# A change to a kernel

A Trainium2 kernel in Tile for eight cores. Each change is traced through the code before it is run; then its result is given, and at the end why.

## The reference

~~~python
import numpy as np
import jax
import jax.numpy as jnp
def _softmax(x, axis=-1):
    return jax.nn.softmax(x, axis=axis)
def _gelu(x):
    return jax.nn.gelu(x, approximate=True)
def _silu(x):
    return jax.nn.silu(x)
def _sigmoid(x):
    return jax.nn.sigmoid(x)
def _layernorm(x, axis=-1, eps=1e-5):
    m = jnp.mean(x, axis=axis, keepdims=True)
    v = jnp.var(x, axis=axis, keepdims=True)
    return (x - m) / jnp.sqrt(v + eps)
def _scatter_add(tgt, idx, src, axis=0):
    return tgt.at[idx].add(src)
def _segment_sum(src, seg, n):
    return jax.ops.segment_sum(src, seg, n)
kernel_name = 'mk_conv_seq_d1_conv_nchw512_abba49'
def setup_float32(seed: int = 0):
    np.random.seed(seed)
    _w = jnp.asarray
    def _rec_inputs():
        import jax
        import jax.numpy as jnp
        _gk = jax.random.key(0)
        x = 7.22e-05 + 1 * jax.random.normal(jax.random.fold_in(_gk, 1), (16, 512, 32, 32), jnp.float32)
        return x
    x = _rec_inputs()
    def _L0_conv_setup():
        import jax, jax.numpy as jnp
        import numpy as np
        import math
        B, C, H, W = (16, 512, 32, 32)
        GROUPS = 32
        EPS = 1e-05
        def group_norm(x, w, b):
            Bx, Cx, Hx, Wx = x.shape
            xg = x.reshape(Bx, GROUPS, Cx // GROUPS, Hx, Wx)
            mean = xg.mean(axis=(2, 3, 4), keepdims=True)
            var = xg.var(axis=(2, 3, 4), keepdims=True)
            xg = (xg - mean) * jax.lax.rsqrt(var + EPS)
            xn = xg.reshape(Bx, Cx, Hx, Wx)
            return xn * w[None, :, None, None] + b[None, :, None, None]
        key = jax.random.key(0)
        ks = jax.random.split(key, 4)
        x = jax.random.normal(ks[0], (B, C, H, W), dtype=jnp.float32)
        gn_w = jnp.ones((C,), dtype=jnp.float32)
        gn_b = jnp.zeros((C,), dtype=jnp.float32)
        qkv_w = jax.random.normal(ks[1], (3 * C, C), dtype=jnp.float32) * (1.0 / math.sqrt(C))
        qkv_b = jnp.zeros((3 * C,), dtype=jnp.float32)
        out_w = jax.random.normal(ks[2], (C, C), dtype=jnp.float32) * (1.0 / math.sqrt(C))
        out_b = jnp.zeros((C,), dtype=jnp.float32)
        return {'x': x, 'gn_w': gn_w, 'gn_b': gn_b, 'qkv_w': qkv_w, 'qkv_b': qkv_b, 'out_w': out_w, 'out_b': out_b}
    _L0_conv_all = _L0_conv_setup()
    _L0_conv_in = {k: v for k, v in _L0_conv_all.items() if k in ('gn_w', 'gn_b', 'qkv_w', 'qkv_b', 'out_w', 'out_b', )}
    del _L0_conv_all
    return {
        "x": x,
        "L0_conv_gn_w": _L0_conv_in["gn_w"],
        "L0_conv_gn_b": _L0_conv_in["gn_b"],
        "L0_conv_qkv_w": _L0_conv_in["qkv_w"],
        "L0_conv_qkv_b": _L0_conv_in["qkv_b"],
        "L0_conv_out_w": _L0_conv_in["out_w"],
        "L0_conv_out_b": _L0_conv_in["out_b"],
    }
def reference_float32(x, L0_conv_gn_w, L0_conv_gn_b, L0_conv_qkv_w, L0_conv_qkv_b, L0_conv_out_w, L0_conv_out_b):
    import jax
    import jax.numpy as jnp
    def _L0_conv_ref(x, gn_w, gn_b, qkv_w, qkv_b, out_w, out_b):
        import jax, jax.numpy as jnp
        import numpy as np
        import math
        B, C, H, W = (16, 512, 32, 32)
        GROUPS = 32
        EPS = 1e-05
        def group_norm(x, w, b):
            Bx, Cx, Hx, Wx = x.shape
            xg = x.reshape(Bx, GROUPS, Cx // GROUPS, Hx, Wx)
            mean = xg.mean(axis=(2, 3, 4), keepdims=True)
            var = xg.var(axis=(2, 3, 4), keepdims=True)
            xg = (xg - mean) * jax.lax.rsqrt(var + EPS)
            xn = xg.reshape(Bx, Cx, Hx, Wx)
            return xn * w[None, :, None, None] + b[None, :, None, None]
        Bx, Cx, Hx, Wx = x.shape
        N = Hx * Wx
        h = group_norm(x, gn_w, gn_b)
        hf = h.reshape(Bx, Cx, N)
        qkv = jnp.einsum('oc,bcn->bon', qkv_w, hf) + qkv_b[None, :, None]
        q, k, v = jnp.split(qkv, 3, axis=1)
        q = q.transpose(0, 2, 1)
        v = v.transpose(0, 2, 1)
        scale = 1.0 / math.sqrt(Cx)
        attn = jnp.einsum('bnc,bcm->bnm', q, k) * scale
        attn = jax.nn.softmax(attn, axis=-1)
        o = jnp.einsum('bnm,bmc->bnc', attn, v)
        o = o.transpose(0, 2, 1)
        o = jnp.einsum('oc,bcn->bon', out_w, o) + out_b[None, :, None]
        return x + o.reshape(Bx, Cx, Hx, Wx)
    def _gn(v, G=32, eps=1e-5):
        B_, C_, H_, W_ = v.shape
        g = v.reshape(B_, G, C_ // G, H_, W_)
        m = jnp.mean(g, axis=(2, 3, 4), keepdims=True)
        s = jnp.var(g, axis=(2, 3, 4), keepdims=True)
        return ((g - m) / jnp.sqrt(s + eps)).reshape(v.shape)
    def _ln_c(v, eps=1e-6):
        m = jnp.mean(v, axis=1, keepdims=True)
        s = jnp.var(v, axis=1, keepdims=True)
        return (v - m) / jnp.sqrt(s + eps)
    def _ln_t(v, eps=1e-5):
        m = jnp.mean(v, axis=-1, keepdims=True)
        s = jnp.var(v, axis=-1, keepdims=True)
        return (v - m) / jnp.sqrt(s + eps)
    def _to_tokens(v):
        B_, C_, H_, W_ = v.shape
        return v.reshape(B_, C_, H_ * W_).transpose(0, 2, 1)
    def _from_tokens(t, like):
        B_, C_, H_, W_ = like.shape
        return t.transpose(0, 2, 1).reshape(B_, C_, H_, W_)
    x = _L0_conv_ref(x, L0_conv_gn_w, L0_conv_gn_b, L0_conv_qkv_w, L0_conv_qkv_b, L0_conv_out_w, L0_conv_out_b)
    return x
_drawn_inputs = setup_float32
def setup_float32(seed=0):
    import zlib
    import numpy as np
    out = dict(_drawn_inputs(seed))
    spreads = {'L0_conv_gn_w': (1.0, 0.6),
     'L0_conv_gn_b': (0.0, 0.1),
     'L0_conv_qkv_b': (0.0, 0.1),
     'L0_conv_out_b': (0.0, 0.1)}
    factors = {}
    for name, (base, spread) in spreads.items():
        noise = np.random.default_rng([zlib.crc32(name.encode()), seed]).standard_normal(out[name].shape)
        drawn = base * np.exp(spread * noise) if base else spread * noise
        out[name] = jnp.asarray(drawn.astype(out[name].dtype))
    for name, factor in factors.items():
        out[name] = (out[name] * factor).astype(out[name].dtype)
    return out
def setup_inputs():
    return {k: jnp.asarray(v).astype(jnp.bfloat16) for k, v in setup_float32(0).items()}
def reference(**inputs):
    out = reference_float32(**{k: v.astype(jnp.float32) for k, v in inputs.items()})
    return jax.tree.map(lambda v: v.astype(jnp.bfloat16), out)
~~~

## The kernel

This version passes the check below.

~~~python
import math
import concourse.bass as bass
import concourse.tile as tile
from concourse import mybir
from concourse.libnrt import get_dma_mask_from_physical, logical_to_physical_core_id
BF = mybir.dt.bfloat16
F32 = mybir.dt.float32
I32 = mybir.dt.int32
ACT = mybir.ActivationFunctionType
ALU = mybir.AluOpType
AX = mybir.AxisListType
ET = mybir.EngineType
P = 128
C = 512
N = 1024
KT = 4
NT = 8
EPS = 1e-5
SCALE = 1.0 / math.sqrt(512.0)
SUM_LO = 1e-18
SUM_HI = 1e18
def input_shard_spec():
    return {"x": (("core_a", "core_b", "hbm"), None, None, None)}
def kernel(tc, ins, outs):
    nc = tc.nc
    x, gn_w, gn_b = ins["x"], ins["L0_conv_gn_w"], ins["L0_conv_gn_b"]
    qkv_w, qkv_b = ins["L0_conv_qkv_w"], ins["L0_conv_qkv_b"]
    out_w, out_b = ins["L0_conv_out_w"], ins["L0_conv_out_b"]
    out = outs[0]
    groups = [list(range(8))]
    out_v = out[:, :, :, :].rearrange("(r t) c h w -> t r c (h w)", t=2)
    mm = nc.tensor.matmul
    rounds = [(0, ct, 0, N) for ct in range(KT)] + [(1, ct, hf * 512, 512) for hf in range(2) for ct in range(KT)]
    with (
        tc.sbuf_pool(name="const", bufs=1) as cp,
        tc.sbuf_pool(name="work", bufs=1) as wp,
        tc.sbuf_pool(name="tmp", bufs=3) as tp,
        tc.sbuf_pool(name="small", bufs=4) as sp,
        tc.psum_pool(name="pS", bufs=4) as ps_s,
        tc.psum_pool(name="pA", bufs=4) as ps_acc,
        tc.tile_pool(name="dram", bufs=1, space=bass.MemoryType.DRAM) as dp,
    ):
        land_d = dp.tile([4, 8, P, N], BF, name="land_d", addr_space="Local")
        land_s = cp.tile([P, 8, 7, 512], BF, name="land_s")
        def land(r, rank):
            return land_d[r, rank] if r < 4 else land_s[:, r - 4, rank - 1, :]
        def acc():
            return ps_acc.tile([P, 512], F32, name="acc")
        def sps():
            return ps_s.tile([P, 512], F32, name="S")
        wq = cp.tile([P, KT, C], BF, name="wq")
        wk = cp.tile([P, KT, C], BF, name="wk")
        wv = cp.tile([P, KT, C], BF, name="wv")
        wo = cp.tile([P, KT, C], BF, name="wo")
        xs = [cp.tile([P, KT, N], BF, name=f"x{b}") for b in range(2)]
        x_d = [x[b].rearrange("(k p) h w -> p k (h w)", p=P) for b in range(2)]
        gw = cp.tile([P, KT], BF, name="gw")
        gb = cp.tile([P, KT], BF, name="gb")
        bq = cp.tile([P, KT], BF, name="bq")
        bv = cp.tile([P, KT], BF, name="bv")
        bo = cp.tile([P, KT], BF, name="bo")
        nc.gpsimd.dma_start(gw[:], gn_w[:].rearrange("(k p) -> p k", p=P))
        nc.gpsimd.dma_start(gb[:], gn_b[:].rearrange("(k p) -> p k", p=P))
        nc.gpsimd.dma_start(bq[:], qkv_b[0:C].rearrange("(k p) -> p k", p=P))
        nc.gpsimd.dma_start(bv[:], qkv_b[2 * C : 3 * C].rearrange("(k p) -> p k", p=P))
        nc.gpsimd.dma_start(bo[:], out_b[:].rearrange("(k p) -> p k", p=P))
        with tc.manual_schedule(engines={ET.SP, ET.Activation}):
            for k in range(KT):
                (nc.sync if k % 2 == 0 else nc.scalar).dma_start(xs[0][:, k, :], x_d[0][:, k, :])
            for k2 in range(2):
                lo, hi = 2 * k2, 2 * k2 + 2
                nc.sync.dma_start(wq[:, lo:hi, :], qkv_w[lo * P : hi * P, :].rearrange("(k p) c -> p k c", p=P))
                nc.scalar.dma_start(wk[:, lo:hi, :], qkv_w[C + lo * P : C + hi * P, :].rearrange("(k p) c -> p k c", p=P))
            nc.sync.dma_start(xs[1][:], x_d[1])
            nc.sync.dma_start(wo[:], out_w[:, :].rearrange("(k p) c -> p k c", p=P))
            nc.sync.dma_start(wv[:], qkv_w[2 * C : 3 * C, :].rearrange("(k p) c -> p k c", p=P))
        ident = cp.tile([P, P], BF, name="ident")
        nc.gpsimd.memset(ident[:], 0.0)
        nc.gpsimd.affine_select(
            out=ident[:], in_=ident[:], compare_op=ALU.not_equal, fill=1.0,
            base=0, pattern=[[-1, P]], channel_multiplier=1,
        )
        ones = cp.tile([P, P], BF, name="ones")
        nc.gpsimd.memset(ones[:], 1.0)
        gavg = cp.tile([P, P], F32, name="gavg")
        nc.gpsimd.memset(gavg[:], 1.0 / 16.0)
        g3 = gavg[:].rearrange("p (g j) -> p g j", j=16)
        nc.gpsimd.affine_select(
            out=g3, in_=g3, compare_op=ALU.is_ge, fill=0.0,
            base=0, pattern=[[-16, 8], [0, 16]], channel_multiplier=1,
        )
        nc.gpsimd.affine_select(
            out=g3, in_=g3, compare_op=ALU.is_ge, fill=0.0,
            base=15, pattern=[[16, 8], [0, 16]], channel_multiplier=-1,
        )
        hs = [cp.tile([P, KT, N], BF, name=f"h{b}") for b in range(2)]
        def gn_stats(b, k):
            st = sp.tile([P, 2, 6], F32, name="bst")
            for i in range(2):
                nc.vector.bn_stats(st[:, i, :], xs[b][:, k, i * 512 : (i + 1) * 512])
            sq = sp.tile([P, 4], F32, name="sq")
            nc.vector.bn_aggr(sq[:, 0:2], st[:].rearrange("p a s -> p (a s)"))
            nc.vector.tensor_tensor(sq[:, 2:3], sq[:, 0:1], sq[:, 0:1], ALU.mult)
            return sq
        def gn_apply(b, k, sq):
            pg = acc()
            mm(pg[:, 0:3], gavg[:], sq[:, 0:3], start=True, stop=True)
            gm = sp.tile([P, 4], F32, name="gm")
            nc.vector.tensor_copy(gm[:, 0:3], pg[:, 0:3])
            var = sp.tile([P, 4], F32, name="var")
            nc.vector.scalar_tensor_tensor(var[:, 0:1], gm[:, 0:1], gm[:, 0:1], gm[:, 2:3], ALU.mult, ALU.subtract)
            nc.vector.scalar_tensor_tensor(var[:, 1:2], gm[:, 1:2], EPS, var[:, 0:1], ALU.add, ALU.subtract)
            nc.scalar.activation(var[:, 2:3], var[:, 1:2], ACT.Ln)
            nc.scalar.activation(var[:, 3:4], var[:, 2:3], ACT.Exp, scale=-0.5)
            ad = sp.tile([P, 2], F32, name="ad")
            nc.vector.tensor_tensor(ad[:, 0:1], var[:, 3:4], gw[:, k : k + 1], ALU.mult)
            nc.vector.scalar_tensor_tensor(ad[:, 1:2], gm[:, 0:1], ad[:, 0:1], gb[:, k : k + 1], ALU.mult, ALU.subtract)
            nc.vector.tensor_scalar(hs[b][:, k, :], xs[b][:, k, :], ad[:, 0:1], ad[:, 1:2], ALU.mult, ALU.subtract)
        msb = cp.tile([P, KT, C], BF, name="msb")
        kb = cp.tile([P, KT], F32, name="kb")
        wot = cp.tile([P, KT, C], BF, name="wot")
        wpt = cp.tile([P, KT, C], BF, name="wpt")
        ob = cp.tile([P, KT], F32, name="ob")
        def prep_m():
            pms = [sps() for _ in range(KT)]
            for k in range(KT):
                for j in range(KT):
                    mm(pms[j][:], wq[:, k, j * P : (j + 1) * P], wk[:, k, :], start=k == 0, stop=k == KT - 1)
            for j in range(KT):
                (nc.scalar.copy if j % 2 else nc.vector.tensor_copy)(msb[:, j, :], pms[j][:])
            pk = acc()
            for j in range(KT):
                for k in range(KT):
                    mm(pk[:, j : j + 1], wk[:, k, j * P : (j + 1) * P], bq[:, k : k + 1], start=k == 0, stop=k == KT - 1)
            nc.vector.tensor_copy(kb[:], pk[:, 0:KT])
        def prep_out():
            for j in range(KT):
                pt = acc()
                for i in range(KT):
                    mm(pt[:, i * P : (i + 1) * P], wo[:, i, j * P : (j + 1) * P], ident[:], start=True, stop=True)
                nc.scalar.copy(wot[:, j, :], pt[:])
            for j in range(KT):
                pm = acc()
                for k in range(KT):
                    mm(pm[:], wv[:, k, j * P : (j + 1) * P], wot[:, k, :], start=k == 0, stop=k == KT - 1)
                nc.scalar.copy(wpt[:, j, :], pm[:])
            pk = acc()
            for j in range(KT):
                for k in range(KT):
                    mm(pk[:, j : j + 1], wot[:, k, j * P : (j + 1) * P], bv[:, k : k + 1], start=k == 0, stop=k == KT - 1)
            nc.vector.tensor_tensor(ob[:], pk[:, 0:KT], bo[:], ALU.add)
        t_t = [wp.tile([P, KT, N], BF, name="t", bufs=2) for b in range(2)]
        v_t = [wp.tile([P, NT, C], BF, name="v") for b in range(2)]
        at_t = [[wp.tile([P, NT, 512], BF, name=f"at{hf}") for hf in range(2)] for b in range(2)]
        rr_t = [[wp.tile([P, 512], F32, name=f"rr{hf}") for hf in range(2)] for b in range(2)]
        def t_proj(b):
            for hf in range(2):
                pts = [acc() for _ in range(KT)]
                order = [(k, j) for k in range(KT) for j in range(KT)] if (b == 0 and hf == 0) else [(k, j) for j in range(KT) for k in range(KT)]
                for k, j in order:
                    mm(pts[j][:], msb[:, k, j * P : (j + 1) * P], hs[b][:, k, hf * 512 : (hf + 1) * 512], start=k == 0, stop=k == KT - 1)
                for j in range(KT):
                    nc.scalar.activation(t_t[b][:, j, hf * 512 : (hf + 1) * 512], pts[j][:], ACT.Identity, bias=kb[:, j : j + 1])
        def v_proj(b):
            for i in range(NT):
                pv = acc()
                for k in range(KT):
                    mm(pv[:], hs[b][:, k, i * P : (i + 1) * P], wpt[:, k, :], start=k == 0, stop=k == KT - 1)
                nc.scalar.copy(v_t[b][:, i, :], pv[:])
        def scores(b, hf):
            at = at_t[b][hf]
            sums = []
            for i in range(NT):
                pS = sps()
                for k in range(KT):
                    mm(pS[:], hs[b][:, k, i * P : (i + 1) * P], t_t[b][:, k, hf * 512 : (hf + 1) * 512], start=k == 0, stop=k == KT - 1)
                nc.scalar.activation(at[:, i, :], pS[:], ACT.Exp, scale=SCALE)
                if i % 2:
                    s = tp.tile([P, 512], BF, name="s1")
                    nc.vector.tensor_tensor(s[:], at[:, i - 1, :], at[:, i, :], ALU.add)
                    sums.append(s)
                if i % 4 == 3:
                    s = tp.tile([P, 512], BF, name="s2")
                    nc.vector.tensor_tensor(s[:], sums[-2][:], sums[-1][:], ALU.add)
                    sums[-2:] = [s]
            s = tp.tile([P, 512], BF, name="s3")
            nc.vector.tensor_tensor(s[:], sums[0][:], sums[1][:], ALU.add)
            return s
        def row_sums(b, hf, s):
            ps = acc()
            mm(ps[:], ones[:], s[:], start=True, stop=True)
            lg = tp.tile([P, 512], F32, name="lg")
            nc.scalar.activation(lg[:], ps[:], ACT.Ln)
            nc.scalar.activation(rr_t[b][hf][:], lg[:], ACT.Exp, scale=-1.0)
        def guard(b, ss):
            nb = 4 * len(ss)
            pf = acc()
            for q, (hf, s) in enumerate(ss):
                for j in range(4):
                    mm(pf[:, q * 4 + j : q * 4 + j + 1], s[:, j * P : (j + 1) * P], ones[:, 0:1], start=True, stop=True)
            c1 = sp.tile([P, 8], F32, name="c1")
            nc.vector.tensor_scalar(c1[:, 0:nb], pf[:, 0:nb], SUM_HI, SUM_LO, ALU.min, ALU.max)
            bad = sp.tile([P, 8], BF, name="bad")
            nc.vector.tensor_tensor(bad[:, 0:nb], c1[:, 0:nb], pf[:, 0:nb], ALU.not_equal)
            return bad, nb
        def guard_count(bad, nb):
            pc = acc()
            mm(pc[0:nb, 0:1], bad[:, 0:nb], ones[:, 0:1], start=True, stop=True)
            cnt = sp.tile([8, 1], BF, name="cnt")
            nc.vector.tensor_copy(cnt[0:nb, :], pc[0:nb, 0:1])
            mm(pc[0:1, 8:9], cnt[0:nb, :], ones[0:nb, 0:1], start=True, stop=True)
            fl = sp.tile([1, 1], I32, name="fl")
            nc.vector.tensor_copy(fl[:], pc[0:1, 8:9])
            return nc.values_load(fl[:], engines=[ET.PE, ET.Activation, ET.DVE], min_val=0, max_val=1 << 20, skip_runtime_bounds_check_because="only compared with zero")
        def safe_softmax(b, hf):
            at = at_t[b][hf]
            nc.vector.memset(rr_t[b][hf][:], 1.0)
            for i in range(4):
                n0 = hf * 512 + i * P
                pS = [sps() for _ in range(2)]
                mx = sp.tile([P, 8], F32, name="mx")
                for mh in range(2):
                    for k in range(KT):
                        mm(pS[mh][:], t_t[b][:, k, n0 : n0 + P], hs[b][:, k, mh * 512 : (mh + 1) * 512], start=k == 0, stop=k == KT - 1)
                    nc.vector.reduce_max(mx[:, mh : mh + 1], pS[mh][:], axis=AX.X)
                nc.vector.tensor_tensor(mx[:, 2:3], mx[:, 0:1], mx[:, 1:2], ALU.max)
                nc.vector.tensor_scalar(mx[:, 3:4], mx[:, 2:3], -SCALE, None, ALU.mult)
                ab = sp.tile([P, N], BF, name="ab", bufs=1)
                for mh in range(2):
                    nc.scalar.activation(ab[:, mh * 512 : (mh + 1) * 512], pS[mh][:], ACT.Exp, bias=mx[:, 3:4], scale=SCALE, accum_out=mx[:, 4 + mh : 5 + mh])
                nc.vector.tensor_tensor(mx[:, 6:7], mx[:, 4:5], mx[:, 5:6], ALU.add)
                nc.vector.reciprocal(mx[:, 7:8], mx[:, 6:7])
                dg = sp.tile([P, P], BF, name="dg", bufs=1)
                nc.vector.tensor_scalar(dg[:], ident[:], mx[:, 7:8], None, ALU.mult)
                for q in range(2):
                    pt = acc()
                    for j in range(4):
                        mb = q * 4 + j
                        mm(pt[:, j * P : (j + 1) * P], ab[:, mb * P : (mb + 1) * P], dg[:], start=True, stop=True)
                    nc.vector.tensor_copy(at[:, q * 4 : (q + 1) * 4, i * P : (i + 1) * P], pt[:].rearrange("p (j n) -> p j n", j=4))
        def n_arrive(r):
            root = logical_to_physical_core_id(0)
            return sum(
                bin(get_dma_mask_from_physical(logical_to_physical_core_id(s), root)).count("1")
                for s in range(1, 8)
            )
        def flush(cc, r):
            b, ct, n0, nl = rounds[r]
            src = land_d[r, 1:8] if r < 4 else land_s[:, r - 4, :, :]
            cc.wait_inc(cc.sems[r], n_arrive(r), acquire=[src])
            dst = out_v[b, 1:8, ct * P : (ct + 1) * P, n0 : n0 + nl]
            if r >= 4:
                dst = dst.rearrange("r c n -> c r n")
            nc.sync.dma_start(dst, src)
        def send(cc, r, o):
            b, ct, n0, nl = rounds[r]
            for arm in tc.SwitchCoreId([ET.Pool, ET.SP], n=128):
                rank = arm.logical % 8
                root = logical_to_physical_core_id(arm.logical - rank)
                if rank == 0:
                    cc.wait_entry_barrier(synchronizes=[land_d[0]])
                    nc.sync.dma_start(out_v[b, 0, ct * P : (ct + 1) * P, n0 : n0 + nl], o[:])
                    if r > 0:
                        flush(cc, r - 1)
                    if r == len(rounds) - 1:
                        flush(cc, r)
                else:
                    cc.remote_dma(
                        land(r, rank), o[:], remote_sem=cc.sems[r],
                        pid=root % 8, routing_id=arm.pa.rid,
                        dma_engine_mask=get_dma_mask_from_physical(arm.pa.phys, root),
                    )
        def av(b, ct, hf, o_ap):
            po = acc()
            for k in range(NT):
                mm(po[:], v_t[b][:, k, ct * P : (ct + 1) * P], at_t[b][hf][:, k, :], start=k == 0, stop=k == NT - 1)
            tm = tp.tile([P, 512], F32, name="tm")
            nc.vector.tensor_tensor(tm[:], po[:], rr_t[b][hf][:], ALU.mult)
            nc.vector.scalar_tensor_tensor(o_ap, tm[:], ob[:, ct : ct + 1], xs[b][:, ct, hf * 512 : (hf + 1) * 512], ALU.add, ALU.add)
        with (
            tc.collective(replica_groups=groups, shared_outs=[land_d[:], land_s[:]], sems=len(rounds)) as cc,
            tc.manual_schedule(engines={ET.PE}),
        ):
            prep_m()
            sq0 = [gn_stats(0, k) for k in range(KT)]
            for k in range(KT):
                gn_apply(0, k, sq0[k])
            t_proj(0)
            s0 = [scores(0, hf) for hf in range(2)]
            sq1 = [gn_stats(1, k) for k in range(KT)]
            prep_out()
            for hf in range(2):
                row_sums(0, hf, s0[hf])
            bad = guard(0, list(enumerate(s0)))
            v_proj(0)
            for k in range(KT):
                gn_apply(1, k, sq1[k])
            rv = guard_count(*bad)
            t_proj(1)
            with tc.If(rv > 0):
                for hf in range(2):
                    safe_softmax(0, hf)
            for ct in range(KT):
                o = cp.tile([P, N], BF, name=f"o0_{ct}")
                for hf in range(2):
                    av(0, ct, hf, o[:, hf * 512 : (hf + 1) * 512])
                send(cc, ct, o)
            s1 = scores(1, 0)
            v_proj(1)
            row_sums(1, 0, s1)
            bad = guard(1, [(0, s1)])
            rv = guard_count(*bad)
            def out1(hf, ct):
                o = cp.tile([P, 512], BF, name=f"o1_{hf}_{ct}")
                av(1, ct, hf, o[:])
                send(cc, 4 + hf * 4 + ct, o)
            with tc.If(rv > 0):
                safe_softmax(1, 0)
            out1(0, 0)
            out1(0, 1)
            s1 = scores(1, 1)
            out1(0, 2)
            row_sums(1, 1, s1)
            bad = guard(1, [(1, s1)])
            rv = guard_count(*bad)
            out1(0, 3)
            with tc.If(rv > 0):
                safe_softmax(1, 1)
            for ct in range(KT):
                out1(1, ct)
~~~

## The check

Each version is built for the chip and then run in the instruction-level simulator with its race detector on. The run must end, and the outputs must be finite and agree with the reference within bounds. A version can fail by a data race, a semaphore race, a deadlock, NaN or inf, wrong values, a read of memory that it has not written, or a refusal by the build. The simulator fills memory that was never written with NaN and refuses most reads of bytes that still belong to an earlier tile. Tile gives a tile its slot at its first write; tiles of one tag take their slots in the order in which the code first writes them, while other ready work may be reordered; a deadlock over slots is found when the kernel is built. The race detector takes semaphore waits and drains, with what follows from them, as order. Queue order serves between TensorE's matmuls and transposes, except in the row-tile case below; on another engine it does not order a compute instruction's write after an earlier compute instruction's read, whatever the distance. It also counts as data races, when nothing orders them, two engines on one PSUM bank and 32-partition quadrant, reads included; two matmuls from different row tiles of one tiling mode into one bank and quadrant; and two Pool instructions in which different Q7 cores both read or both write the same 16 partitions, the cores being counted from each operand's start partition. A wait on an engine's compute instruction covers its earlier compute instructions. Most reads of SBUF or PSUM bytes last written under another tensor's name are refused, padding included.

## Change 1, to the kernel above

~~~diff
--- before.py
+++ after.py
@@ -19,8 +19,10 @@
 SCALE = 1.0 / math.sqrt(512.0)
 SUM_LO = 1e-18
 SUM_HI = 1e18
+SEGS = [[(0, 512), (512, 512)], [(0, 512), (512, 256), (768, 256)]]
 def input_shard_spec():
-    return {"x": (("core_a", "core_b", "hbm"), None, None, None)}
+    axes = ("core_a", "core_b", "hbm")
+    return {"x": (axes, None, None, None), "L0_conv_out_w": (axes, None)}
 def kernel(tc, ins, outs):
     nc = tc.nc
     x, gn_w, gn_b = ins["x"], ins["L0_conv_gn_w"], ins["L0_conv_gn_b"]
@@ -30,7 +32,9 @@
     groups = [list(range(8))]
     out_v = out[:, :, :, :].rearrange("(r t) c h w -> t r c (h w)", t=2)
     mm = nc.tensor.matmul
-    rounds = [(0, ct, 0, N) for ct in range(KT)] + [(1, ct, hf * 512, 512) for hf in range(2) for ct in range(KT)]
+    rounds = [(0, ct, 0, N) for ct in range(KT)]
+    rounds += [(1, ct, n0, nl) for n0, nl in SEGS[1] for ct in range(KT)]
+    NR = len(rounds)
     with (
         tc.sbuf_pool(name="const", bufs=1) as cp,
         tc.sbuf_pool(name="work", bufs=1) as wp,
@@ -41,9 +45,11 @@
         tc.tile_pool(name="dram", bufs=1, space=bass.MemoryType.DRAM) as dp,
     ):
         land_d = dp.tile([4, 8, P, N], BF, name="land_d", addr_space="Local")
-        land_s = cp.tile([P, 8, 7, 512], BF, name="land_s")
+        land_s = cp.tile([P, KT, 7, N], BF, name="land_s")
+        wall = cp.tile([P, 8, 258], BF, name="wall")
         def land(r, rank):
-            return land_d[r, rank] if r < 4 else land_s[:, r - 4, rank - 1, :]
+            b, ct, n0, nl = rounds[r]
+            return land_d[ct, rank] if b == 0 else land_s[:, ct, rank - 1, n0 : n0 + nl]
         def acc():
             return ps_acc.tile([P, 512], F32, name="acc")
         def sps():
@@ -51,29 +57,27 @@
         wq = cp.tile([P, KT, C], BF, name="wq")
         wk = cp.tile([P, KT, C], BF, name="wk")
         wv = cp.tile([P, KT, C], BF, name="wv")
-        wo = cp.tile([P, KT, C], BF, name="wo")
+        wor = cp.tile([64, C], BF, name="wor")
         xs = [cp.tile([P, KT, N], BF, name=f"x{b}") for b in range(2)]
         x_d = [x[b].rearrange("(k p) h w -> p k (h w)", p=P) for b in range(2)]
-        gw = cp.tile([P, KT], BF, name="gw")
-        gb = cp.tile([P, KT], BF, name="gb")
-        bq = cp.tile([P, KT], BF, name="bq")
-        bv = cp.tile([P, KT], BF, name="bv")
-        bo = cp.tile([P, KT], BF, name="bo")
-        nc.gpsimd.dma_start(gw[:], gn_w[:].rearrange("(k p) -> p k", p=P))
-        nc.gpsimd.dma_start(gb[:], gn_b[:].rearrange("(k p) -> p k", p=P))
-        nc.gpsimd.dma_start(bq[:], qkv_b[0:C].rearrange("(k p) -> p k", p=P))
-        nc.gpsimd.dma_start(bv[:], qkv_b[2 * C : 3 * C].rearrange("(k p) -> p k", p=P))
-        nc.gpsimd.dma_start(bo[:], out_b[:].rearrange("(k p) -> p k", p=P))
+        vecs = cp.tile([20, P], BF, name="vecs")
         with tc.manual_schedule(engines={ET.SP, ET.Activation}):
             for k in range(KT):
                 (nc.sync if k % 2 == 0 else nc.scalar).dma_start(xs[0][:, k, :], x_d[0][:, k, :])
+            for i, d in enumerate((gn_w[:], gn_b[:], qkv_b[0:C], qkv_b[2 * C : 3 * C], out_b[:])):
+                nc.gpsimd.dma_start(vecs[4 * i : 4 * i + 4, :], d.rearrange("(k p) -> k p", p=P))
             for k2 in range(2):
                 lo, hi = 2 * k2, 2 * k2 + 2
                 nc.sync.dma_start(wq[:, lo:hi, :], qkv_w[lo * P : hi * P, :].rearrange("(k p) c -> p k c", p=P))
                 nc.scalar.dma_start(wk[:, lo:hi, :], qkv_w[C + lo * P : C + hi * P, :].rearrange("(k p) c -> p k c", p=P))
-            nc.sync.dma_start(xs[1][:], x_d[1])
-            nc.sync.dma_start(wo[:], out_w[:, :].rearrange("(k p) c -> p k c", p=P))
+            for k2 in range(2):
+                nc.sync.dma_start(xs[1][:, 2 * k2 : 2 * k2 + 2, :], x_d[1][:, 2 * k2 : 2 * k2 + 2, :])
+            nc.sync.dma_start(wor[:], out_w[:, :])
             nc.sync.dma_start(wv[:], qkv_w[2 * C : 3 * C, :].rearrange("(k p) c -> p k c", p=P))
+        warm = cp.tile([P, 512], BF, name="warm")
+        nc.vector.memset(warm[:], 0.0)
+        epst = cp.tile([P, 1], F32, name="epst")
+        nc.vector.memset(epst[:], EPS)
         ident = cp.tile([P, P], BF, name="ident")
         nc.gpsimd.memset(ident[:], 0.0)
         nc.gpsimd.affine_select(
@@ -94,134 +98,154 @@
             base=15, pattern=[[16, 8], [0, 16]], channel_multiplier=-1,
         )
         hs = [cp.tile([P, KT, N], BF, name=f"h{b}") for b in range(2)]
-        def gn_stats(b, k):
-            st = sp.tile([P, 2, 6], F32, name="bst")
-            for i in range(2):
-                nc.vector.bn_stats(st[:, i, :], xs[b][:, k, i * 512 : (i + 1) * 512])
-            sq = sp.tile([P, 4], F32, name="sq")
-            nc.vector.bn_aggr(sq[:, 0:2], st[:].rearrange("p a s -> p (a s)"))
-            nc.vector.tensor_tensor(sq[:, 2:3], sq[:, 0:1], sq[:, 0:1], ALU.mult)
-            return sq
-        def gn_apply(b, k, sq):
-            pg = acc()
-            mm(pg[:, 0:3], gavg[:], sq[:, 0:3], start=True, stop=True)
-            gm = sp.tile([P, 4], F32, name="gm")
-            nc.vector.tensor_copy(gm[:, 0:3], pg[:, 0:3])
-            var = sp.tile([P, 4], F32, name="var")
-            nc.vector.scalar_tensor_tensor(var[:, 0:1], gm[:, 0:1], gm[:, 0:1], gm[:, 2:3], ALU.mult, ALU.subtract)
-            nc.vector.scalar_tensor_tensor(var[:, 1:2], gm[:, 1:2], EPS, var[:, 0:1], ALU.add, ALU.subtract)
-            nc.scalar.activation(var[:, 2:3], var[:, 1:2], ACT.Ln)
-            nc.scalar.activation(var[:, 3:4], var[:, 2:3], ACT.Exp, scale=-0.5)
-            ad = sp.tile([P, 2], F32, name="ad")
-            nc.vector.tensor_tensor(ad[:, 0:1], var[:, 3:4], gw[:, k : k + 1], ALU.mult)
-            nc.vector.scalar_tensor_tensor(ad[:, 1:2], gm[:, 0:1], ad[:, 0:1], gb[:, k : k + 1], ALU.mult, ALU.subtract)
-            nc.vector.tensor_scalar(hs[b][:, k, :], xs[b][:, k, :], ad[:, 0:1], ad[:, 1:2], ALU.mult, ALU.subtract)
         msb = cp.tile([P, KT, C], BF, name="msb")
         kb = cp.tile([P, KT], F32, name="kb")
-        wot = cp.tile([P, KT, C], BF, name="wot")
-        wpt = cp.tile([P, KT, C], BF, name="wpt")
+        vt = cp.tile([P, 20], F32, name="vt")
+        bqv = cp.tile([P, 8], BF, name="bqv")
+        wot = cp.tile([P, KT, 2, 64], BF, name="wot")
+        wps = cp.tile([P, 258], BF, name="wps")
         ob = cp.tile([P, KT], F32, name="ob")
+        def warm_pe(n):
+            pw = acc()
+            for _ in range(n):
+                mm(pw[:], warm[:, 0:P], warm[:], start=True, stop=True)
+        def load_vecs():
+            pv = acc()
+            mm(pv[:, 0:20], vecs[:], ident[0:20, 0:20], start=True, stop=True)
+            nc.vector.tensor_copy(vt[:], pv[:, 0:20])
+            nc.vector.tensor_copy(bqv[:], pv[:, 8:16])
+        def gn_stats(b):
+            sq = sp.tile([P, KT, 3], F32, name="sq")
+            for k in range(KT):
+                st = sp.tile([P, 2, 6], F32, name="bst")
+                for i in range(2):
+                    nc.vector.bn_stats(st[:, i, :], xs[b][:, k, i * 512 : (i + 1) * 512])
+                nc.vector.bn_aggr(sq[:, k, 0:2], st[:].rearrange("p a s -> p (a s)"))
+            nc.vector.tensor_tensor(sq[:, :, 2], sq[:, :, 0], sq[:, :, 0], ALU.mult)
+            return sq
+        def gn_apply(b, sq):
+            pg = acc()
+            mm(pg[:, 0:12], gavg[:], sq[:].rearrange("p k s -> p (k s)"), start=True, stop=True)
+            gm = sp.tile([P, KT, 3], F32, name="gm")
+            nc.vector.tensor_copy(gm[:].rearrange("p k s -> p (k s)"), pg[:, 0:12])
+            v = sp.tile([P, 6, KT], F32, name="var")
+            nc.vector.tensor_tensor(v[:, 0, :], gm[:, :, 0], gm[:, :, 0], ALU.mult)
+            nc.vector.tensor_tensor(v[:, 1, :], gm[:, :, 1], gm[:, :, 2], ALU.add)
+            nc.vector.tensor_tensor(v[:, 2, :], v[:, 1, :], v[:, 0, :], ALU.subtract)
+            nc.scalar.activation(v[:, 3, :], v[:, 2, :], ACT.Sqrt, bias=epst[:])
+            nc.vector.reciprocal(v[:, 4, :], v[:, 3, :])
+            ad = sp.tile([P, 2, KT], F32, name="ad")
+            nc.vector.tensor_tensor(ad[:, 0, :], v[:, 4, :], vt[:, 0:4], ALU.mult)
+            nc.vector.tensor_tensor(v[:, 5, :], gm[:, :, 0], ad[:, 0, :], ALU.mult)
+            nc.vector.tensor_tensor(ad[:, 1, :], v[:, 5, :], vt[:, 4:8], ALU.subtract)
+            for k in range(KT):
+                nc.vector.tensor_scalar(hs[b][:, k, :], xs[b][:, k, :], ad[:, 0, k : k + 1], ad[:, 1, k : k + 1], ALU.mult, ALU.subtract)
         def prep_m():
             pms = [sps() for _ in range(KT)]
             for k in range(KT):
                 for j in range(KT):
                     mm(pms[j][:], wq[:, k, j * P : (j + 1) * P], wk[:, k, :], start=k == 0, stop=k == KT - 1)
             for j in range(KT):
-                (nc.scalar.copy if j % 2 else nc.vector.tensor_copy)(msb[:, j, :], pms[j][:])
+                nc.scalar.copy(msb[:, j, :], pms[j][:])
             pk = acc()
             for j in range(KT):
                 for k in range(KT):
-                    mm(pk[:, j : j + 1], wk[:, k, j * P : (j + 1) * P], bq[:, k : k + 1], start=k == 0, stop=k == KT - 1)
+                    mm(pk[:, j : j + 1], wk[:, k, j * P : (j + 1) * P], bqv[:, k : k + 1], start=k == 0, stop=k == KT - 1)
             nc.vector.tensor_copy(kb[:], pk[:, 0:KT])
-        def prep_out():
-            for j in range(KT):
-                pt = acc()
-                for i in range(KT):
-                    mm(pt[:, i * P : (i + 1) * P], wo[:, i, j * P : (j + 1) * P], ident[:], start=True, stop=True)
-                nc.scalar.copy(wot[:, j, :], pt[:])
-            for j in range(KT):
-                pm = acc()
-                for k in range(KT):
-                    mm(pm[:], wv[:, k, j * P : (j + 1) * P], wot[:, k, :], start=k == 0, stop=k == KT - 1)
-                nc.scalar.copy(wpt[:, j, :], pm[:])
-            pk = acc()
+        def prep_out_slice():
+            pt = acc()
+            for i in range(KT):
+                mm(pt[:, i * 64 : (i + 1) * 64], wor[:, i * P : (i + 1) * P], ident[0:64, 0:64], start=True, stop=True)
+            for q in range(2):
+                nc.scalar.copy(wot[:, :, q, :], pt[:, 0:256].rearrange("p (i c) -> p i c", i=KT))
+            pm = acc()
             for j in range(KT):
                 for k in range(KT):
-                    mm(pk[:, j : j + 1], wot[:, k, j * P : (j + 1) * P], bv[:, k : k + 1], start=k == 0, stop=k == KT - 1)
-            nc.vector.tensor_tensor(ob[:], pk[:, 0:KT], bo[:], ALU.add)
+                    mm(pm[:, j * 64 : (j + 1) * 64], wv[:, k, j * P : (j + 1) * P], wot[:, k, 0, :], start=k == 0, stop=k == KT - 1)
+            for k in range(KT):
+                mm(pm[:, 256:257], wot[:, k, :, :].rearrange("p q c -> p (q c)"), bqv[:, 4 + k : 5 + k], start=k == 0, stop=k == KT - 1)
+            nc.scalar.copy(wps[:, 0:256], pm[:, 0:256])
+            nc.scalar.copy(wps[:, 256:258].bitcast(F32), pm[:, 256:257])
+        def gather_out(cc):
+            cc.remote_dma_broadcast_einops(wall[:], wps[:], remote_sem=cc.sems[NR], repeat="R p f -> S p R f")
+            cc.wait_inc(cc.sems[NR], 16, acquire=[wall[:]])
+        def out_bias():
+            for q in range(2):
+                part = slice(q * 64, q * 64 + 64)
+                src = wall[part, :, 256:258].bitcast(F32).rearrange("p (k q) o -> p k (q o)", q=2)[:, :, q]
+                nc.vector.tensor_tensor(ob[part, :], src, vt[part, 16:20], ALU.add)
         t_t = [wp.tile([P, KT, N], BF, name="t", bufs=2) for b in range(2)]
         v_t = [wp.tile([P, NT, C], BF, name="v") for b in range(2)]
         at_t = [[wp.tile([P, NT, 512], BF, name=f"at{hf}") for hf in range(2)] for b in range(2)]
         rr_t = [[wp.tile([P, 512], F32, name=f"rr{hf}") for hf in range(2)] for b in range(2)]
-        def t_proj(b):
-            for hf in range(2):
+        def at_ap(b, n0, nl, i):
+            hf, o = divmod(n0, 512)
+            return at_t[b][hf][:, i, o : o + nl]
+        def rr_ap(b, n0, nl):
+            hf, o = divmod(n0, 512)
+            return rr_t[b][hf][:, o : o + nl]
+        def t_proj(b, hf):
+            if b == 0:
+                pts = [acc() for _ in range(KT)] if hf == 0 else [sps() for _ in range(KT)]
+                order = [(k, j) for k in range(KT) for j in range(KT)] if hf == 0 else [(k, j) for j in range(KT) for k in range(KT)]
+            else:
                 pts = [acc() for _ in range(KT)]
-                order = [(k, j) for k in range(KT) for j in range(KT)] if (b == 0 and hf == 0) else [(k, j) for j in range(KT) for k in range(KT)]
-                for k, j in order:
-                    mm(pts[j][:], msb[:, k, j * P : (j + 1) * P], hs[b][:, k, hf * 512 : (hf + 1) * 512], start=k == 0, stop=k == KT - 1)
-                for j in range(KT):
-                    nc.scalar.activation(t_t[b][:, j, hf * 512 : (hf + 1) * 512], pts[j][:], ACT.Identity, bias=kb[:, j : j + 1])
-        def v_proj(b):
-            for i in range(NT):
-                pv = acc()
-                for k in range(KT):
-                    mm(pv[:], hs[b][:, k, i * P : (i + 1) * P], wpt[:, k, :], start=k == 0, stop=k == KT - 1)
-                nc.scalar.copy(v_t[b][:, i, :], pv[:])
-        def scores(b, hf):
-            at = at_t[b][hf]
+                order = [(k, j) for j in range(KT) for k in range(KT)]
+            for k, j in order:
+                mm(pts[j][:], msb[:, k, j * P : (j + 1) * P], hs[b][:, k, hf * 512 : (hf + 1) * 512], start=k == 0, stop=k == KT - 1)
+            for j in range(KT):
+                nc.scalar.activation(t_t[b][:, j, hf * 512 : (hf + 1) * 512], pts[j][:], ACT.Identity, bias=kb[:, j : j + 1])
+        def v_proj(b, i):
+            pv = acc()
+            for k in range(KT):
+                mm(pv[:], hs[b][:, k, i * P : (i + 1) * P], wall[:, :, k * 64 : (k + 1) * 64], start=k == 0, stop=k == KT - 1)
+            nc.scalar.copy(v_t[b][:, i, :], pv[:])
+        def scores(b, n0, nl, hook=None):
             sums = []
             for i in range(NT):
                 pS = sps()
                 for k in range(KT):
-                    mm(pS[:], hs[b][:, k, i * P : (i + 1) * P], t_t[b][:, k, hf * 512 : (hf + 1) * 512], start=k == 0, stop=k == KT - 1)
-                nc.scalar.activation(at[:, i, :], pS[:], ACT.Exp, scale=SCALE)
+                    mm(pS[:, 0:nl], hs[b][:, k, i * P : (i + 1) * P], t_t[b][:, k, n0 : n0 + nl], start=k == 0, stop=k == KT - 1)
+                nc.scalar.activation(at_ap(b, n0, nl, i), pS[:, 0:nl], ACT.Exp, scale=SCALE)
                 if i % 2:
                     s = tp.tile([P, 512], BF, name="s1")
-                    nc.vector.tensor_tensor(s[:], at[:, i - 1, :], at[:, i, :], ALU.add)
+                    nc.vector.tensor_tensor(s[:, 0:nl], at_ap(b, n0, nl, i - 1), at_ap(b, n0, nl, i), ALU.add)
                     sums.append(s)
                 if i % 4 == 3:
                     s = tp.tile([P, 512], BF, name="s2")
-                    nc.vector.tensor_tensor(s[:], sums[-2][:], sums[-1][:], ALU.add)
+                    nc.vector.tensor_tensor(s[:, 0:nl], sums[-2][:, 0:nl], sums[-1][:, 0:nl], ALU.add)
                     sums[-2:] = [s]
+                if hook is not None:
+                    hook(i)
             s = tp.tile([P, 512], BF, name="s3")
-            nc.vector.tensor_tensor(s[:], sums[0][:], sums[1][:], ALU.add)
+            nc.vector.tensor_tensor(s[:, 0:nl], sums[0][:, 0:nl], sums[1][:, 0:nl], ALU.add)
             return s
-        def row_sums(b, hf, s):
+        def row_sums(b, n0, nl, s, prev=None):
             ps = acc()
-            mm(ps[:], ones[:], s[:], start=True, stop=True)
-            lg = tp.tile([P, 512], F32, name="lg")
-            nc.scalar.activation(lg[:], ps[:], ACT.Ln)
-            nc.scalar.activation(rr_t[b][hf][:], lg[:], ACT.Exp, scale=-1.0)
-        def guard(b, ss):
-            nb = 4 * len(ss)
-            pf = acc()
-            for q, (hf, s) in enumerate(ss):
-                for j in range(4):
-                    mm(pf[:, q * 4 + j : q * 4 + j + 1], s[:, j * P : (j + 1) * P], ones[:, 0:1], start=True, stop=True)
-            c1 = sp.tile([P, 8], F32, name="c1")
-            nc.vector.tensor_scalar(c1[:, 0:nb], pf[:, 0:nb], SUM_HI, SUM_LO, ALU.min, ALU.max)
-            bad = sp.tile([P, 8], BF, name="bad")
-            nc.vector.tensor_tensor(bad[:, 0:nb], c1[:, 0:nb], pf[:, 0:nb], ALU.not_equal)
-            return bad, nb
-        def guard_count(bad, nb):
-            pc = acc()
-            mm(pc[0:nb, 0:1], bad[:, 0:nb], ones[:, 0:1], start=True, stop=True)
-            cnt = sp.tile([8, 1], BF, name="cnt")
-            nc.vector.tensor_copy(cnt[0:nb, :], pc[0:nb, 0:1])
-            mm(pc[0:1, 8:9], cnt[0:nb, :], ones[0:nb, 0:1], start=True, stop=True)
-            fl = sp.tile([1, 1], I32, name="fl")
-            nc.vector.tensor_copy(fl[:], pc[0:1, 8:9])
-            return nc.values_load(fl[:], engines=[ET.PE, ET.Activation, ET.DVE], min_val=0, max_val=1 << 20, skip_runtime_bounds_check_because="only compared with zero")
-        def safe_softmax(b, hf):
-            at = at_t[b][hf]
-            nc.vector.memset(rr_t[b][hf][:], 1.0)
-            for i in range(4):
-                n0 = hf * 512 + i * P
+            mm(ps[:, 0:nl], ones[:], s[:, 0:nl], start=True, stop=True)
+            lim = sp.tile([1, 4], F32, name="lim")
+            nc.vector.tensor_reduce(lim[:, 0:1], ps[0:1, 0:nl], axis=AX.X, op=ALU.max)
+            nc.vector.tensor_reduce(lim[:, 1:2], ps[0:1, 0:nl], axis=AX.X, op=ALU.min)
+            if prev is None:
+                nc.vector.tensor_scalar(lim[:, 2:3], lim[:, 0:1], SUM_HI, None, ALU.is_gt)
+            else:
+                nc.vector.scalar_tensor_tensor(lim[:, 2:3], lim[:, 0:1], SUM_HI, prev[:], ALU.is_gt, ALU.add)
+            fl = sp.tile([1, 1], F32, name="fl")
+            nc.vector.scalar_tensor_tensor(fl[:], lim[:, 1:2], SUM_LO, lim[:, 2:3], ALU.is_lt, ALU.add)
+            fi = sp.tile([1, 1], I32, name="fi")
+            nc.vector.tensor_copy(fi[:], fl[:])
+            nc.vector.reciprocal(rr_ap(b, n0, nl), ps[:, 0:nl])
+            return fl, fi
+        def safe_softmax(b, n0, nl):
+            nc.vector.memset(rr_ap(b, n0, nl), 1.0)
+            for m0 in range(n0, n0 + nl, P):
+                hf, o = divmod(m0, 512)
+                at = at_t[b][hf]
                 pS = [sps() for _ in range(2)]
                 mx = sp.tile([P, 8], F32, name="mx")
                 for mh in range(2):
                     for k in range(KT):
-                        mm(pS[mh][:], t_t[b][:, k, n0 : n0 + P], hs[b][:, k, mh * 512 : (mh + 1) * 512], start=k == 0, stop=k == KT - 1)
+                        mm(pS[mh][:], t_t[b][:, k, m0 : m0 + P], hs[b][:, k, mh * 512 : (mh + 1) * 512], start=k == 0, stop=k == KT - 1)
                     nc.vector.reduce_max(mx[:, mh : mh + 1], pS[mh][:], axis=AX.X)
                 nc.vector.tensor_tensor(mx[:, 2:3], mx[:, 0:1], mx[:, 1:2], ALU.max)
                 nc.vector.tensor_scalar(mx[:, 3:4], mx[:, 2:3], -SCALE, None, ALU.mult)
@@ -237,7 +261,15 @@
                     for j in range(4):
                         mb = q * 4 + j
                         mm(pt[:, j * P : (j + 1) * P], ab[:, mb * P : (mb + 1) * P], dg[:], start=True, stop=True)
-                    nc.vector.tensor_copy(at[:, q * 4 : (q + 1) * 4, i * P : (i + 1) * P], pt[:].rearrange("p (j n) -> p j n", j=4))
+                    nc.vector.tensor_copy(at[:, q * 4 : (q + 1) * 4, o : o + P], pt[:].rearrange("p (j n) -> p j n", j=4))
+        def guarded(b, segs, fi):
+            rv = nc.values_load(
+                fi[:], engines=[ET.PE, ET.Activation, ET.DVE], min_val=0, max_val=1 << 20,
+                skip_runtime_bounds_check_because="only compared with zero",
+            )
+            with tc.If(rv > 0):
+                for n0, nl in segs:
+                    safe_softmax(b, n0, nl)
         def n_arrive(r):
             root = logical_to_physical_core_id(0)
             return sum(
@@ -246,13 +278,16 @@
             )
         def flush(cc, r):
             b, ct, n0, nl = rounds[r]
-            src = land_d[r, 1:8] if r < 4 else land_s[:, r - 4, :, :]
+            src = land_d[ct, 1:8] if b == 0 else land_s[:, ct, :, n0 : n0 + nl]
             cc.wait_inc(cc.sems[r], n_arrive(r), acquire=[src])
             dst = out_v[b, 1:8, ct * P : (ct + 1) * P, n0 : n0 + nl]
-            if r >= 4:
+            if b == 1:
                 dst = dst.rearrange("r c n -> c r n")
             nc.sync.dma_start(dst, src)
-        def send(cc, r, o):
+        sent = []
+        def send(cc, o):
+            r = len(sent)
+            sent.append(r)
             b, ct, n0, nl = rounds[r]
             for arm in tc.SwitchCoreId([ET.Pool, ET.SP], n=128):
                 rank = arm.logical % 8
@@ -262,7 +297,7 @@
                     nc.sync.dma_start(out_v[b, 0, ct * P : (ct + 1) * P, n0 : n0 + nl], o[:])
                     if r > 0:
                         flush(cc, r - 1)
-                    if r == len(rounds) - 1:
+                    if r == NR - 1:
                         flush(cc, r)
                 else:
                     cc.remote_dma(
@@ -270,61 +305,73 @@
                         pid=root % 8, routing_id=arm.pa.rid,
                         dma_engine_mask=get_dma_mask_from_physical(arm.pa.phys, root),
                     )
-        def av(b, ct, hf, o_ap):
+        def av(b, ct, n0, nl, o_ap):
             po = acc()
             for k in range(NT):
-                mm(po[:], v_t[b][:, k, ct * P : (ct + 1) * P], at_t[b][hf][:, k, :], start=k == 0, stop=k == NT - 1)
+                mm(po[:, 0:nl], v_t[b][:, k, ct * P : (ct + 1) * P], at_ap(b, n0, nl, k), start=k == 0, stop=k == NT - 1)
             tm = tp.tile([P, 512], F32, name="tm")
-            nc.vector.tensor_tensor(tm[:], po[:], rr_t[b][hf][:], ALU.mult)
-            nc.vector.scalar_tensor_tensor(o_ap, tm[:], ob[:, ct : ct + 1], xs[b][:, ct, hf * 512 : (hf + 1) * 512], ALU.add, ALU.add)
+            nc.vector.tensor_tensor(tm[:, 0:nl], po[:, 0:nl], rr_ap(b, n0, nl), ALU.mult)
+            nc.vector.scalar_tensor_tensor(o_ap, tm[:, 0:nl], ob[:, ct : ct + 1], xs[b][:, ct, n0 : n0 + nl], ALU.add, ALU.add)
         with (
-            tc.collective(replica_groups=groups, shared_outs=[land_d[:], land_s[:]], sems=len(rounds)) as cc,
-            tc.manual_schedule(engines={ET.PE}),
+            tc.collective(replica_groups=groups, shared_outs=[land_d[:], land_s[:], wall[:]], sems=NR + 1) as cc,
+            tc.manual_schedule(engines={ET.PE, ET.Activation, ET.DVE}),
         ):
+            dummy = sp.tile([P, 2], F32, name="dummy")
+            nc.scalar.activation(dummy[:, 0:1], epst[:], ACT.Sqrt)
+            warm_pe(10)
+            load_vecs()
             prep_m()
-            sq0 = [gn_stats(0, k) for k in range(KT)]
-            for k in range(KT):
-                gn_apply(0, k, sq0[k])
-            t_proj(0)
-            s0 = [scores(0, hf) for hf in range(2)]
-            sq1 = [gn_stats(1, k) for k in range(KT)]
-            prep_out()
+            sq0 = gn_stats(0)
+            gn_apply(0, sq0)
+            t_proj(0, 0)
+            prep_out_slice()
+            gather_out(cc)
+            t_proj(0, 1)
+            sq1 = gn_stats(1)
+            gn_apply(1, sq1)
+            nc.scalar.activation(dummy[:, 1:2], epst[:], ACT.Exp)
+            (a0, a1), (b0, b1, b2) = SEGS
+            state = {}
+            s_a0 = scores(0, *a0)
+            def hook_a(i):
+                if i == 2:
+                    state["a0"] = row_sums(0, *a0, s_a0)
+            s_a1 = scores(0, *a1, hook=hook_a)
+            out_bias()
+            for i in range(NT):
+                v_proj(0, i)
+                if i == 1:
+                    _, fi0 = row_sums(0, *a1, s_a1, prev=state["a0"][0])
             for hf in range(2):
-                row_sums(0, hf, s0[hf])
-            bad = guard(0, list(enumerate(s0)))
-            v_proj(0)
-            for k in range(KT):
-                gn_apply(1, k, sq1[k])
-            rv = guard_count(*bad)
-            t_proj(1)
-            with tc.If(rv > 0):
-                for hf in range(2):
-                    safe_softmax(0, hf)
+                t_proj(1, hf)
+            guarded(0, SEGS[0], fi0)
             for ct in range(KT):
                 o = cp.tile([P, N], BF, name=f"o0_{ct}")
-                for hf in range(2):
-                    av(0, ct, hf, o[:, hf * 512 : (hf + 1) * 512])
-                send(cc, ct, o)
-            s1 = scores(1, 0)
-            v_proj(1)
-            row_sums(1, 0, s1)
-            bad = guard(1, [(0, s1)])
-            rv = guard_count(*bad)
-            def out1(hf, ct):
-                o = cp.tile([P, 512], BF, name=f"o1_{hf}_{ct}")
-                av(1, ct, hf, o[:])
-                send(cc, 4 + hf * 4 + ct, o)
-            with tc.If(rv > 0):
-                safe_softmax(1, 0)
-            out1(0, 0)
-            out1(0, 1)
-            s1 = scores(1, 1)
-            out1(0, 2)
-            row_sums(1, 1, s1)
-            bad = guard(1, [(1, s1)])
-            rv = guard_count(*bad)
-            out1(0, 3)
-            with tc.If(rv > 0):
-                safe_softmax(1, 1)
+                for n0, nl in SEGS[0]:
+                    av(0, ct, n0, nl, o[:, n0 : n0 + nl])
+                send(cc, o)
+            def out1(seg, ct):
+                n0, nl = seg
+                o = cp.tile([P, nl], BF, name=f"o1_{n0}_{ct}")
+                av(1, ct, n0, nl, o[:])
+                send(cc, o)
+            s_b0 = scores(1, *b0)
+            for i in range(NT):
+                v_proj(1, i)
+                if i == 1:
+                    _, fi1 = row_sums(1, *b0, s_b0)
+            guarded(1, [b0], fi1)
+            out1(b0, 0)
+            out1(b0, 1)
+            s_b1 = scores(1, *b1)
+            out1(b0, 2)
+            _, fi2 = row_sums(1, *b1, s_b1)
+            s_b2 = scores(1, *b2)
+            out1(b0, 3)
+            _, fi3 = row_sums(1, *b2, s_b2)
+            guarded(1, [b1], fi2)
             for ct in range(KT):
-                out1(1, ct)
+                out1(b1, ct)
+            guarded(1, [b2], fi3)
+            for ct in range(KT):
+                out1(b2, ct)
~~~

### Trace

1. Hunks in diff order.
- `SEGS` cuts image 1 into widths 512, 256, 256. `L0_conv_out_w` becomes sharded, and `rounds` grows to 4 + 12 = 16 with `NR` = 16.
- `land_s` is `[P, KT, 7, N]`, and `wall [P, 8, 258]` is new.
- `wor [64, C]` replaces `wo`. `vecs [20, P]` replaces five vectors. `warm` and `epst` are new.
- Group norm is batched over k with `Sqrt` and reciprocal. `vt`, `bqv` and `wps` are new, `wot` becomes `[P,4,2,64]`, and `wpt` goes.
- `gather_out` broadcasts on `cc.sems[NR]`. `out_bias` follows.
- `scores`, `av` and `safe_softmax` take (n0, nl). `row_sums` absorbs the guard, and `lg`, `c1`, `bad` and `cnt` go.
- `send` counts its own rounds. PE, Activation and DVE are now all manually ordered.

2. Space. `land_s` was 8·7·512·2 = 57344 bytes and is now 4·7·1024·2 = 57344. `wall` adds 4128, `warm` 1024, `wps` 516. `wo` falls from 4096 to 1024, `wot` from 4096 to 1024, `wpt` drops 4096, and `lg` drops 3·2048. The o1 tiles stay at 8 KiB. The total shrinks.

3. Vectors. Does `mm(pv[:, 0:20], vecs[:], ident[0:20, 0:20])` place them properly? K = 20, M = 128, N = 20, so column 4i+k holds block k of vector i. Thus vt 0:4 is gn_w, 4:8 is gn_b, 8:12 is bq, 12:16 is bv, 16:20 is bo. `bqv` copies 8:16, so 0:4 is bq and 4:8 is bv. All 20 rows are written by the five Pool DMAs. The uses agree.

4. Group norm. gm holds mean, mean of variances, and mean of squared means. v1 = gm1 + gm2, v2 = v1 − mean², then `Sqrt` with bias EPS and a reciprocal. ad0 = rstd·w, ad1 = mean·ad0 − b, and h = x·ad0 − ad1. That matches the reference. All three columns of `sq` are written for k = 0..3 before the matmul.

5. Output weight slice. `wor[:, i*P:(i+1)*P]` has K = 64, M = 128, so pt column i·64+c holds out_w[c, i·128+p]. Both copies fill q = 0 and 1. `pm` column j·64+c is the product for input channel j·128+p. The bias group writes 256:257 after the four column groups. Its start flag clears the bank's written bits but not data, as the Trainium skill's PSUM page says, and the earlier groups have already ended. M is 128 through `(q c)`, so partition p carries channel p % 64.

6. `wps[:, 256:258].bitcast(F32)` begins at byte 512, and each row of `wall` is 516 bytes, so both are four-byte aligned. In `out_bias`, rank R = 2k+q owns channels 64R.., and channel k·128+q·64+c sits on partition q·64+c. The index picks exactly rank 2k+q. Both SBUF inputs start at partition 0 or both at 64. No quadrant mismatch arises.

7. `v_proj` moves `wall[:, :, k*64:(k+1)*64]`, 8·64 = 512 columns in channel order R·64+c, into `pv[:]` of 512. The element counts agree. Whether the builder wants equal ranks of the two shapes is not printed.

8. The gather. Each core's `wps` is written in all 258 columns before the broadcast. `wait_inc(cc.sems[NR], 16, acquire=[wall[:]])` precedes every PE or DVE read of `wall`. Is 16 the full count? Eight senders at two increments each would give 16, but the helper's engine split is not printed. The semaphore index 16 is valid with `sems=NR + 1`, and no round shares it. `wall` is in `shared_outs`.

9. Can fp32 bytes carried as bf16 trip a NaN check? The low half of a bias word has an all-ones exponent about once in 256. With 64 distinct values on 8 cores, such a pattern is likely somewhere. A byte copy keeps the bits, and `out_bias` reads them as F32. `v_proj` never touches 256:258. The danger exists only if the simulator judges the DMA's elements as bf16 numbers, which the printed lines do not settle.

10. PSUM slots. Of the `acc` tiles, the first four are warm, pv, pk and pg. `t_proj(0, 0)` then takes four as those free. pt waits for Activation's first Identity, which depends on PE work already issued. `t_proj(0, 1)` takes four `S` tiles freed by the msb copies. DVE's order is vt, bqv, kb, stats, apply, and none waits on a later PE matmul. No cycle is seen.

11. Hook. In scores(0,512), after i = 2, PE runs the sum of `s_a0`. DVE has made that s3 before a1's first s1, so PE can proceed. s1 tile 4 reuses tile 1's slot after the first s2, which precedes it on DVE. For `v_proj(0)` at i = 1 the row sum of a1 needs s3, whose inputs are the exps already queued on Activation. This holds too.

12. `row_sums`. Only DVE reads `ps`, so no two reading engines share the bank. `fl` and `fi` have four slots and five uses (a0, a1, b0, b1, b2). The first `fl` is last read at a1, and the first `fi` is never read, so the fifth write finds a slot. All partitions of `ps` hold the same sums, so testing row 0 suffices. The flag is 0, 1 or 2, and `fi` is written before `values_load`.

13. Reused work tiles. `at0`, `v` and `rr0` of image 1 are first written after the `av(0, ...)` reads in program order: at_t[1][0] by `scores(1, 0, 512)`, rr by the sum at i = 1, v by `v_proj(1, 0)`. PE's earlier av matmuls do not wait on these. `at1` has 0:256 written by b1 and 256:512 by b2. `safe_softmax` for b1 covers m0 = 512 and 640, o = 0 and 128, leaving b2's columns alone.

14. Rounds. Calls come as ct 0..3 of image 0, then b0 0..3, b1 0..3, b2 0..3, hence r = 0..15 matching `rounds`. For r = 4 the landing is columns 0:512, for r = 8 it is 512:768, for r = 15 it is ct 3, 768:1024. `flush` reads the same slices after its own semaphore, and r = 15 flushes both 14 and 15. Regions are disjoint and never reused.

15. Weighing. Arithmetic, indices, slots and orders close. The riskiest new access is the read of `wall` by `v_proj` and `out_bias`, closed by `cc.wait_inc(cc.sems[NR], 16, acquire=[wall[:]])` if the count is right. The residual doubts are that count, the raw fp32 halves in a bf16 transfer (E), and the 3-D moving operand (H). The forecast is a pass.

Verdict before the run: it passes the check (chance of passing: 73 in 100).

### Result

The version produced NaN or inf.

~~~text
concourse.bass_interp.WorkerFailure: Worker process crashed during simulation: 1 (exit code 1)
Worker 1 raised bass_rust.NonfiniteError: wps_166 has 4 nan elements, 0.012112403100775194%
~~~

## Trying a fix

Step 9 found this: `wps` has 128·258 = 33024 bf16 elements, and 4 are 0.0121 percent. They are likely low halves of two bias words, each doubled by `q`. The repair sends finite bf16 numbers: a rounded bias in column 256, its remainder in 257.

~~~diff
--- before.py
+++ after.py
@@ -165,6 +165,6 @@
             for k in range(KT):
                 mm(pm[:, 256:257], wot[:, k, :, :].rearrange("p q c -> p (q c)"), bqv[:, 4 + k : 5 + k], start=k == 0, stop=k == KT - 1)
-            nc.scalar.copy(wps[:, 0:256], pm[:, 0:256])
-            nc.scalar.copy(wps[:, 256:258].bitcast(F32), pm[:, 256:257])
+            nc.scalar.copy(wps[:, 0:257], pm[:, 0:257])
+            nc.vector.tensor_tensor(wps[:, 257:258], pm[:, 256:257], wps[:, 256:257], ALU.subtract)
         def gather_out(cc):
             cc.remote_dma_broadcast_einops(wall[:], wps[:], remote_sem=cc.sems[NR], repeat="R p f -> S p R f")
@@ -173,6 +173,7 @@
             for q in range(2):
                 part = slice(q * 64, q * 64 + 64)
-                src = wall[part, :, 256:258].bitcast(F32).rearrange("p (k q) o -> p k (q o)", q=2)[:, :, q]
-                nc.vector.tensor_tensor(ob[part, :], src, vt[part, 16:20], ALU.add)
+                src = wall[part, :, 256:258].rearrange("p (k q) o -> p k q o", q=2)
+                nc.vector.tensor_tensor(ob[part, :], src[:, :, q, 0], src[:, :, q, 1], ALU.add)
+                nc.vector.tensor_tensor(ob[part, :], ob[part, :], vt[part, 16:20], ALU.add)
         t_t = [wp.tile([P, KT, N], BF, name="t", bufs=2) for b in range(2)]
         v_t = [wp.tile([P, NT, C], BF, name="v") for b in range(2)]
~~~

Both bias columns are now ordinary finite bf16 numbers whose sum keeps about sixteen bits. The subtraction reads `wps[:, 256:257]`, so it follows the Activation copy and the two engines do not share the PSUM bank. It waits on no later PE work, and no space is added. The gather count of 16 is right. The three-dimensional moving operand and the later rounds have not yet run, and could still fail. A pass is likely. Chance of passing: 82 in 100.

The patched version passed the check.

The run confirms that finite numbers in both columns remove the reported NaN, and that no other fault follows; the patched version was not run on a chip. The patch cures what the check reported. It gives up exact fp32 for the bias, because the remainder is rounded, and makes the gather wait for one Vector subtraction. No other printed line packs fp32 into a bf16 tile, so there is no other place to mend.

## Why change 1 failed

Elements are judged in the dtype of the view through which they are read, and the broadcast reads `wps[:]` with no bitcast, as bf16, so each half of an fp32 word stored in that `BF` tile has to be a finite bf16 number by itself. Before the change each core made `ob` in F32 from its own `pk`, and the output tiles that it sent held real bf16 values.

On a chip the broadcast is a byte copy and `out_bias` reads the pair back as F32, so only the checker objects.

The trace in hindsight. Step 9 reached the place and the mechanism, then left it open with "which the printed lines do not settle", and step 15 ranked it as a residual doubt. Its own figures argued for more weight. About 1 in 256 over 64·8 = 512 distinct terms gives about two expected NaN patterns, and roughly 86% for at least one. The only open point was whether the tool judges elements as bf16. The printed code declares `wps` and `wall` as `BF` and sends `wps[:]` uncast, so a finiteness test on that transfer sees bf16. A 73 for passing assumed mostly that no such test runs there.

Step 8 left the count of 16 open. A `repeat=` broadcast is a push, and each of eight senders adds 2 to a receiver's semaphore, so 16 is exact.

Step 7's doubt about the 3-D moving operand was no fault. `v_proj` is untouched by the repair, and the patched version passes.

Step 12 says that the flag is 0, 1 or 2. That holds for one segment alone. With `prev=state["a0"][0]` the flag of a1 adds the two tests of a0 to its own two, so it can reach 4. This is harmless, because `guarded` only asks `rv > 0`.

To carry over. When a change packs fp32 bits into a bf16 tile that a DMA then reads through a bf16 view, ask whether any half-word can read as a bf16 NaN or infinity, and multiply the odds by the number of distinct values. Under a simulator with a finiteness check, a value that is right after the bitcast back can still fail.
